# Expert weights of the cross-attention stage: the high and low parts are stored interleaved in blocks of 256 columns, and the loads, splits and matmuls that use them are re-indexed

A Trainium2 kernel in raw Bass, reviewed for correctness before it was run.

## The reference

~~~python
import numpy as np
import jax
import jax.numpy as jnp
def _softmax(x, axis=-1):
    return jax.nn.softmax(x, axis=axis)
def _gelu(x):
    return jax.nn.gelu(x, approximate=True)
def _silu(x):
    return jax.nn.silu(x)
def _sigmoid(x):
    return jax.nn.sigmoid(x)
def _layernorm(x, axis=-1, eps=1e-05):
    m = jnp.mean(x, axis=axis, keepdims=True)
    v = jnp.var(x, axis=axis, keepdims=True)
    return (x - m) / jnp.sqrt(v + eps)
def _scatter_add(tgt, idx, src, axis=0):
    return tgt.at[idx].add(src)
def _segment_sum(src, seg, n):
    return jax.ops.segment_sum(src, seg, n)
kernel_name = 'mk_decoder_postln_d1_seqx_r4_37e981'
def setup_inputs(seed: int=0):
    np.random.seed(seed)
    _w = jnp.asarray
    def _rec_inputs():
        import jax
        import jax.numpy as jnp
        _rk = jax.random.key(seed)
        x = -0.0005207 + 1.001 * jax.random.normal(jax.random.fold_in(_rk, 1), (16, 128, 256), jnp.float32)
        _lenS = 128 - jax.random.randint(jax.random.fold_in(_rk, 7), (16,), 0, max(1, 128 // 4) + 1, jnp.int32)
        _lenS2 = 128 - jax.random.randint(jax.random.fold_in(_rk, 8), (16,), 0, max(1, 128 // 4) + 1, jnp.int32)
        _ctx_512P = jax.random.normal(jax.random.fold_in(_rk, 11), (16, 16, 128), jnp.float32)
        _ctx_512c = jax.random.dirichlet(jax.random.fold_in(_rk, 511), 0.3 * jnp.ones((16,), jnp.float32), (16, 128))
        _ctx_512t = jnp.einsum('bsk,bkd->bsd', _ctx_512c, _ctx_512P)
        _ctx_512t = _ctx_512t * jax.lax.rsqrt(jnp.mean(jnp.square(_ctx_512t)) + 1e-12) * 0.953939
        ctx_512 = 0.502058 + 0.29099 * (_ctx_512t + 0.3 * jax.random.normal(jax.random.fold_in(_rk, 611), (16, 128, 128), jnp.float32))
        itok_BxS2xS_0_7 = jax.random.randint(jax.random.fold_in(_rk, 12), (16, 128, 128), 0, 8, jnp.int32)
        return (x, ctx_512, itok_BxS2xS_0_7)
    x, ctx_512, itok_BxS2xS_0_7 = _rec_inputs()
    def _L0_attn_setup():
        import jax, jax.numpy as jnp
        import numpy as np
        import math
        B, S, D, H, DH = (4, 512, 256, 8, 64)
        SCALE = 1.0 / math.sqrt(DH)
        EPS = 1e-08
        def _xavier(key, shape, gain):
            std = gain * np.sqrt(2.0 / (shape[0] + shape[1]))
            return (jax.random.normal(key, shape, jnp.float32) * std).astype(jnp.float32)
        def _stable_lse(a, b):
            m = jnp.maximum(a, b)
            return m + jnp.log1p(jnp.exp(-jnp.abs(a - b)))
        key = jax.random.key(seed)
        ks = jax.random.split(key, 7)
        return {'x': jax.random.normal(ks[0], (B, S, D), jnp.float32), 'W_q': _xavier(ks[1], (H * DH, D), 0.1), 'W_k': _xavier(ks[2], (H * DH, D), 0.1), 'W_v': _xavier(ks[3], (D, D), 1.0), 'W_alpha_w': jax.random.normal(ks[4], (H * DH, D), jnp.float32) * 0.01, 'W_alpha_b': jnp.ones((H * DH,), jnp.float32), 'W_o': _xavier(ks[5], (D, D), 0.1)}
    _L0_attn_all = _L0_attn_setup()
    _L0_attn_in = {k: v for k, v in _L0_attn_all.items() if k in ('W_q', 'W_k', 'W_v', 'W_alpha_w', 'W_alpha_b', 'W_o')}
    del _L0_attn_all
    def _L0_xattn_setup():
        import jax, jax.numpy as jnp
        import numpy as np
        key = jax.random.key(seed)
        k1, k2, k3, k4, k5 = jax.random.split(key, 5)
        B, K, S, E, I, D = (4, 2, 128, 8, 256, 512)
        x = jax.random.normal(k1, (B, S, I), dtype=jnp.float32)
        weights = jax.random.uniform(k2, (B, K, S), dtype=jnp.float32)
        ensembles = jax.random.randint(k3, (B, K, S), 0, E, dtype=jnp.int64)
        lim1 = float(np.sqrt(6.0 / (D + I)))
        proj_in = jax.random.uniform(k4, (E, D, I), dtype=jnp.float32, minval=-lim1, maxval=lim1)
        proj_out = jax.random.uniform(k5, (E, I, D), dtype=jnp.float32, minval=-lim1, maxval=lim1)
        return {'x': x, 'weights': weights, 'ensembles': ensembles, 'proj_in': proj_in, 'proj_out': proj_out}
    _L0_xattn_all = _L0_xattn_setup()
    _L0_xattn_in = {k: v for k, v in _L0_xattn_all.items() if k in ('proj_in', 'proj_out')}
    del _L0_xattn_all
    def _L0_ffn_setup():
        import jax, jax.numpy as jnp
        import numpy as np
        D_IN, D_HID = (256, 1024)
        def _ternary(key, shape):
            return jax.random.randint(key, shape, -1, 2).astype(jnp.float32)
        def _tlin(x, w, s):
            return jnp.einsum('bsi,oi->bso', x, w) * s
        key = jax.random.key(seed)
        ks = jax.random.split(key, 12)
        inv = lambda fan: 1.0 / np.sqrt(fan).astype(np.float32)
        return {'x': jax.random.normal(ks[0], (4, 512, D_IN), dtype=jnp.float32), 'w1_w': _ternary(ks[1], (D_HID, D_IN)), 'w1_s': jax.random.uniform(ks[2], (D_HID,), dtype=jnp.float32) * inv(D_IN), 'w2_w': _ternary(ks[3], (D_HID, D_IN)), 'w2_s': jax.random.uniform(ks[4], (D_HID,), dtype=jnp.float32) * inv(D_IN), 'h1_w': _ternary(ks[5], (D_HID, D_HID)), 'h1_s': jax.random.uniform(ks[6], (D_HID,), dtype=jnp.float32) * inv(D_HID), 'h2_w': _ternary(ks[7], (D_HID, D_HID)), 'h2_s': jax.random.uniform(ks[8], (D_HID,), dtype=jnp.float32) * inv(D_HID), 'w3_w': _ternary(ks[9], (D_IN, D_HID)), 'w3_s': jax.random.uniform(ks[10], (D_IN,), dtype=jnp.float32) * inv(D_HID)}
    _L0_ffn_all = _L0_ffn_setup()
    _L0_ffn_in = {k: v for k, v in _L0_ffn_all.items() if k in ('w1_w', 'w1_s', 'w2_w', 'w2_s', 'h1_w', 'h1_s', 'h2_w', 'h2_s', 'w3_w', 'w3_s')}
    del _L0_ffn_all
    return {'x': x, 'ctx_512': ctx_512, 'itok_BxS2xS_0_7': itok_BxS2xS_0_7, 'L0_attn_W_q': _L0_attn_in['W_q'], 'L0_attn_W_k': _L0_attn_in['W_k'], 'L0_attn_W_v': _L0_attn_in['W_v'], 'L0_attn_W_alpha_w': _L0_attn_in['W_alpha_w'], 'L0_attn_W_alpha_b': _L0_attn_in['W_alpha_b'], 'L0_attn_W_o': _L0_attn_in['W_o'], 'L0_xattn_proj_in': _L0_xattn_in['proj_in'], 'L0_xattn_proj_out': _L0_xattn_in['proj_out'], 'L0_ffn_w1_w': _L0_ffn_in['w1_w'], 'L0_ffn_w1_s': _L0_ffn_in['w1_s'], 'L0_ffn_w2_w': _L0_ffn_in['w2_w'], 'L0_ffn_w2_s': _L0_ffn_in['w2_s'], 'L0_ffn_h1_w': _L0_ffn_in['h1_w'], 'L0_ffn_h1_s': _L0_ffn_in['h1_s'], 'L0_ffn_h2_w': _L0_ffn_in['h2_w'], 'L0_ffn_h2_s': _L0_ffn_in['h2_s'], 'L0_ffn_w3_w': _L0_ffn_in['w3_w'], 'L0_ffn_w3_s': _L0_ffn_in['w3_s']}
def reference(x, ctx_512, itok_BxS2xS_0_7, L0_attn_W_q, L0_attn_W_k, L0_attn_W_v, L0_attn_W_alpha_w, L0_attn_W_alpha_b, L0_attn_W_o, L0_xattn_proj_in, L0_xattn_proj_out, L0_ffn_w1_w, L0_ffn_w1_s, L0_ffn_w2_w, L0_ffn_w2_s, L0_ffn_h1_w, L0_ffn_h1_s, L0_ffn_h2_w, L0_ffn_h2_s, L0_ffn_w3_w, L0_ffn_w3_s):
    import jax
    import jax.numpy as jnp
    def _L0_attn_ref(x, W_q, W_k, W_v, W_alpha_w, W_alpha_b, W_o):
        import jax, jax.numpy as jnp
        import numpy as np
        import math
        B, S, D, H, DH = (4, 512, 256, 8, 64)
        SCALE = 1.0 / math.sqrt(DH)
        EPS = 1e-08
        def _xavier(key, shape, gain):
            std = gain * np.sqrt(2.0 / (shape[0] + shape[1]))
            return (jax.random.normal(key, shape, jnp.float32) * std).astype(jnp.float32)
        def _stable_lse(a, b):
            m = jnp.maximum(a, b)
            return m + jnp.log1p(jnp.exp(-jnp.abs(a - b)))
        Bx, Sx, _ = x.shape
        q = (x @ W_q.T).reshape(Bx, Sx, H, DH)
        k = (x @ W_k.T).reshape(Bx, Sx, H, DH)
        v = x @ W_v.T
        b = (q * k).sum(-1) * SCALE
        alpha = (x @ W_alpha_w.T + W_alpha_b).reshape(Bx, Sx, H, DH)
        a = -jax.nn.softplus(alpha).sum(-1)
        vs = jnp.sign(v)
        vs = jnp.where(vs == 0, jnp.ones_like(vs), vs)
        vl = jnp.log(jnp.abs(v) + EPS)
        ln0 = b[:, 0]
        nm0 = b[:, 0, :, None] + vl[:, 0, None, :]
        sg0 = jnp.broadcast_to(vs[:, 0, None, :], nm0.shape)
        y0 = (sg0 * jnp.exp(nm0 - ln0[..., None])).sum(-2)
        def step(carry, inp):
            ln, nm, sg = carry
            a_t, b_t, vl_t, vs_t = inp
            ln = _stable_lse(a_t + ln, b_t)
            dec = a_t[..., None] + nm
            new = b_t[..., None] + vl_t[:, None, :]
            m = jnp.maximum(dec, new)
            ssum = sg * jnp.exp(dec - m) + vs_t[:, None, :] * jnp.exp(new - m)
            nsg = jnp.sign(ssum)
            nsg = jnp.where(nsg == 0, jnp.ones_like(nsg), nsg)
            nm = m + jnp.log(jnp.abs(ssum) + EPS)
            y = (nsg * jnp.exp(nm - ln[..., None])).sum(-2)
            return ((ln, nm, nsg), y)
        xs = (jnp.moveaxis(a[:, 1:], 1, 0), jnp.moveaxis(b[:, 1:], 1, 0), jnp.moveaxis(vl[:, 1:], 1, 0), jnp.moveaxis(vs[:, 1:], 1, 0))
        _, ys = jax.lax.scan(step, (ln0, nm0, sg0), xs)
        y = jnp.concatenate([y0[:, None, :], jnp.moveaxis(ys, 0, 1)], axis=1)
        return y @ W_o.T
    def _L0_xattn_ref(x, weights, ensembles, proj_in, proj_out):
        import jax, jax.numpy as jnp
        import numpy as np
        E = proj_in.shape[0]
        h = jax.nn.relu(jnp.einsum('edi,bsi->bsed', proj_in, x))
        o = jnp.einsum('eid,bsed->bsei', proj_out, h)
        onehot = jax.nn.one_hot(ensembles, E, dtype=x.dtype)
        gate = jnp.einsum('bks,bkse->bse', weights, onehot)
        return jnp.einsum('bsei,bse->bsi', o, gate)
    def _L0_ffn_ref(x, w1_w, w1_s, w2_w, w2_s, h1_w, h1_s, h2_w, h2_s, w3_w, w3_s):
        import jax, jax.numpy as jnp
        import numpy as np
        D_IN, D_HID = (256, 1024)
        def _ternary(key, shape):
            return jax.random.randint(key, shape, -1, 2).astype(jnp.float32)
        def _tlin(x, w, s):
            return jnp.einsum('bsi,oi->bso', x, w) * s
        h = jax.nn.silu(_tlin(x, w1_w, w1_s)) * _tlin(x, w2_w, w2_s)
        h = jax.nn.gelu(_tlin(h, h1_w, h1_s), approximate=False)
        h = jax.nn.gelu(_tlin(h, h2_w, h2_s), approximate=False)
        return _tlin(h, w3_w, w3_s)
    x = _layernorm(x + _L0_attn_ref(x, L0_attn_W_q, L0_attn_W_k, L0_attn_W_v, L0_attn_W_alpha_w, L0_attn_W_alpha_b, L0_attn_W_o), axis=-1)
    x = _layernorm(x + _L0_xattn_ref(x, ctx_512, itok_BxS2xS_0_7, L0_xattn_proj_in, L0_xattn_proj_out), axis=-1)
    x = _layernorm(x + _L0_ffn_ref(x, L0_ffn_w1_w, L0_ffn_w1_s, L0_ffn_w2_w, L0_ffn_w2_s, L0_ffn_h1_w, L0_ffn_h1_s, L0_ffn_h2_w, L0_ffn_h2_s, L0_ffn_w3_w, L0_ffn_w3_s), axis=-1)
    return x
_drawn_inputs = setup_inputs
def setup_inputs(seed=0):
    import zlib
    import numpy as np
    out = dict(_drawn_inputs(seed))
    spreads = {'L0_attn_W_alpha_b': (1.0, 0.2)}
    factors = {'L0_attn_W_q': 8.0,
     'L0_attn_W_k': 8.0,
     'L0_ffn_w1_w': 8.0,
     'L0_ffn_w1_s': 8.0,
     'L0_ffn_w2_w': 8.0,
     'L0_ffn_w2_s': 8.0,
     'L0_ffn_h1_w': 8.0,
     'L0_ffn_h1_s': 8.0,
     'L0_ffn_h2_w': 8.0,
     'L0_ffn_h2_s': 8.0,
     'L0_ffn_w3_w': 8.0,
     'L0_ffn_w3_s': 8.0}
    for name, (base, spread) in spreads.items():
        noise = np.random.default_rng([zlib.crc32(name.encode()), seed]).standard_normal(out[name].shape)
        drawn = base * np.exp(spread * noise) if base else spread * noise
        out[name] = jnp.asarray(drawn.astype(out[name].dtype))
    for name, factor in factors.items():
        out[name] = (out[name] * factor).astype(out[name].dtype)
    return out
~~~

## The kernel before

This version passed the check below.

Parts that the change does not touch are left out, as marked.

~~~python
import math
from contextlib import ExitStack
import numpy as np
import concourse.bass as bass
from concourse import mybir
F32 = mybir.dt.float32
F32R = mybir.dt.float32r
I32 = mybir.dt.int32
U16 = mybir.dt.uint16
ALU = mybir.AluOpType
ACT = mybir.ActivationFunctionType
AX_X = mybir.AxisListType.X
RMAX = bass.bass_isa.ReduceOp.max
P = 128
B, S, D = 16, 128, 256
H, DH = 8, 64
HD = H * DH
E, DX = 8, 512
F = 1024
DC, XC, FC = D // P, DX // P, F // P
J = 4
G = B // J
N = J * S
WP = 3 * HD + D
WX = DC * DX + XC * D
WF = 2 * DC * F + 2 * FC * F + FC * D
PIECE = 512
LN_EPS = 1e-5
EPS = 1e-8
SCALE = 1.0 / math.sqrt(DH)
LOWEST = -3.0e38
WARM = 8
VANISH = EPS * 2.0 ** -26
RAISED = 2.0 ** 40
PIECES = WF // PIECE
assert S == P and B * H == P and WF % PIECE == 0 and PIECES == 2 * (2 * 8 + 6)
def decoder_kernel(nc, x, xT, wproj, wo, wv_rows, wo_rows, alpha_b, ctx, itok, wx, wffn, ffn_s, w3_s, out):
    with ExitStack() as stack:
# ... lines 39 to 43 left out
        def at(name, offset, shape, dt=F32):
            return nc.alloc_sbuf_tensor_at(name, [P, *shape], dt, offset=offset)
        def at_r(name, offset, shape):
            return at(name, offset, shape, F32R)
        def both(name, offset, shape):
            return at(name + "_r", offset, shape, F32R), at(name + "_f", offset, shape)
        def sem(name):
            return stack.enter_context(nc.semaphore(name))
        o_x, o_xh, o_xl = region(B * D * 4), region(B * D * 4), region(B * D * 4)
        o_w, o_ha, o_hb = region(WF * 4), region(2 * FC * N * 4), region(2 * FC * N * 4)
        x_tok = at("x_tok", o_x, [B, D])
        xT_hi = at_r("xT_hi", o_xh, [DC, B * S])
        xT_lo = at_r("xT_lo", o_xl, [DC, B * S])
        def small(name, shape, dt=F32):
            return at(name, region(-(-4 * math.prod(shape) // 32) * 32), shape, dt)
# ... lines 59 to 71 left out
        assert base[0] <= 229344
        xs_hi = at_r("xs_hi", o_xh, [B, DC, S])
        xs_lo, x0T = both("xs_lo", o_xl, [B, DC, S])
        wp_hi = at_r("wp_hi", o_w, [DC, WP])
        wp_lo, wp_raw = both("wp_lo", o_w + 14336, [DC, WP])
        wo_hi = at_r("wo_hi", o_w + 28672, [DC, D])
        wo_lo, wo_raw = both("wo_lo", o_w + 30720, [DC, D])
        u_sb = at("u_sb", o_w, [B, D])
        vT_hi = at_r("vT_hi", o_w + 32768, [DC, B * S])
        vT_lo = at_r("vT_lo", o_w + 49152, [DC, B * S])
        ctx_sb = at("ctx_sb", o_w + 65536, [B, S])
        itok_sb = at("itok_sb", o_w + 73728, [B, S], I32)
        vp = at("vp", o_w + 81920, [2, N])
        masked_late = at("masked_late", o_w + 81920, [14, S])
        sgn = at("sgn", o_w + 86016, [N])
        bias_b = at("bias_b", o_w + 88064, [HD])
        q_sb, k_sb, qk, al, sp = (at(n, o_ha + 4096 * i, [2, HD]) for i, n in enumerate(["q_sb", "k_sb", "qk", "al", "sp"]))
        bT, aT, mT, decT, betT, eT, rT, BT, AT = (
            at(n, o_ha + 20480 + 512 * i, [S]) for i, n in enumerate(
                ["bT", "aT", "mT", "decT", "betT", "eT", "rT", "BT", "AT"]))
        b_tok, a_tok = at("b_tok", o_ha + 26112, [B, H]), at("a_tok", o_ha + 26624, [B, H])
        masked = at("masked", o_ha + 27136, [4, S])
        v_size, v_sizes = at("v_size", o_ha + 29184, [N]), at("v_sizes", o_ha + 31232, [G * DC])
        v_rows = at("v_rows", o_w + 32768, [B, D])
        r_now, v_now, n_now, raw_now, mx_now, sg_now, w_row = (
            at(n, o_w + 49152 + 1024 * i, [D]) for i, n in enumerate(
                ["r_now", "v_now", "n_now", "raw_now", "mx_now", "sg_now", "w_row"]))
        r_heads = at("r_heads", o_w + 57344, [H, D])
        w_scratch = at("w_scratch", o_ha, [B, D])
        wx_both = at_r("wx_both", o_hb, [2, 2, WX])
        wx_hi, wx_lo = wx_both[:, 0], wx_both[:, 1]
        wx_raw = at("wx_raw", o_hb + 2 * WX * 4, [2, WX])
        hx_hi = at_r("hx_hi", o_ha, [2, XC, N])
        hx_lo = at_r("hx_lo", o_ha + 2 * XC * N * 4, [2, XC, N])
        wf_hi, wf_raw = both("wf_hi", o_w, [WF])
        xf_hi, xf_wide = both("xf_hi", o_xh, [DC, N])
        xf_lo = at_r("xf_lo", o_xh + 4096, [DC, N])
        s3_b = at("s3_b", o_xh + 8192, [D])
        y_s = at("y_s", o_xh + 9216, [2, D])
        row_halves = at("row_halves", o_xh + 11264, [J, 2, D], U16)
        turned_halves = at("turned_halves", o_stage, [J, 2, DC, S], U16)
        x_turned = at("x_turned", o_xh + 11264, [DC, N])
        silu = at("silu", o_xl, [2, N])
        hf = at("hf", o_xl + 4096, [3, N])
        xn2 = at("xn2", o_xl + 10240, [J, D])
        ha_hi, ha_wide = both("ha_hi", o_ha, [FC, N])
        ha_lo = at_r("ha_lo", o_ha + FC * N * 4, [FC, N])
        hb_hi, hb_wide = both("hb_hi", o_hb, [FC, N])
        hb_lo = at_r("hb_lo", o_hb + FC * N * 4, [FC, N])
        bank = [stack.enter_context(nc.psum_tensor(f"bank{i}", [P, 512], F32)) for i in range(8)]
        v_dram = nc.dram_tensor("v_dram", (B, S, D), F32, kind="Internal").ap()
        r_dram = nc.dram_tensor("r_dram", (P, S, D), F32, kind="Internal").ap()
# ... lines 124 to 270 left out
        IN, OUT = slice(0, DC * DX), slice(DC * DX, WX)
        COLS = {"q": (0, HD), "k": (HD, HD), "a": (2 * HD, HD), "v": (3 * HD, D)}
        UBANK = [bank[i] for i in (1, 2, 4, 5)]
        DBANK = [bank[i] for i in (2, 3, 6, 7)]
# ... lines 275 to 349 left out
                dve.scalar_tensor_tensor(out=r_now[:, :], in0=sg_now[:, :], scalar=EPS, in1=raw_now[:, :],
                                         op0=ALU.mult, op1=ALU.add).then_inc(s_fall_r, 1)
                dve.wait_ge(s_fall_r, t + 1)
            with dve.Fori(0, B) as b:
                dve.wait_ge(s_fall_rin, 16 * S + 16 + 16 + b * 16)
                dve.tensor_reduce(v_rows[:, bass.ds(b, 1)].rearrange("p o d -> p (o d)"), r_heads[:, :, :].rearrange("p h d -> p d h"),
                                  AX_X, ALU.add).then_inc(s_fall_sum, 1)
            dve.wait_ge(s_fall_sum, B + 1)
            row_products(dve, u_sb, v_rows, D)
            dve.memset(c_tok[:, :], 1.0).then_inc(s_c_ok, 1)
            dve.wait_ge(s_c_ok, 2)
        @block.sync
        def _(sp_):
            def load_first(e):
                for i, part in enumerate((IN, OUT)):
                    sp_.dma_start(wx_raw[:, e, part], wx[e, :, part]).then_inc(wx_in[e][i], 16)
            for i, name in enumerate("aqkv"):
                c0, n = COLS[name]
                if name == "a":
                    sp_.dma_start(wp_raw[:, 0, c0:c0 + n], wproj[:, 0, c0:c0 + n]).then_inc(s_wa_in, 16)
                    sp_.dma_start(wp_raw[:, 1, c0:c0 + n], wproj[:, 1, c0:c0 + n]).then_inc(wp_in[i], 16)
                else:
                    sp_.dma_start(wp_raw[:, :, c0:c0 + n], wproj[:, :, c0:c0 + n]).then_inc(wp_in[i], 16)
                if name == "q":
                    sp_.dma_start(bias_b[:, :], alpha_b.partition_broadcast(P)).then_inc(s_bias_in, 16)
                if name == "k":
                    sp_.dma_start(x0T[:, 2:J], xT[:, 2:J]).then_inc(s_x0T_in, 16)
            for g in range(G - 1):
                b = slice(J * g + J, J * g + 2 * J)
                sp_.wait_ge(s_x0T_in, 16 * g + 16)
                sp_.dma_start(x0T[:, b], xT[:, b]).then_inc(s_x0T_in, 16)
                if g == 0:
                    sp_.dma_start(ctx_sb[:, :, :], ctx).then_inc(s_gate_in, 16)
                    sp_.dma_start(itok_sb[:, :, :], itok).then_inc(s_gate_in, 16)
                if g == 1:
                    load_first(0)
            sp_.dma_start(wo_raw[:, :, :], wo).then_inc(s_wo_in, 16)
            sp_.dma_start(x_tok[:, :, :], x.rearrange("b t d -> t b d")).then_inc(s_xtok_in, 16)
            sp_.dma_start(scales[:, :, :], ffn_s).then_inc(s_small_in, 16)
            load_first(1)
            sp_.wait_ge(s_flag_ok, 1)
            plain = sp_.value_load(flag[0:1, 0:1], min_val=0, max_val=1)
            with sp_.If(plain < 1):
                step_path_dma(sp_)
            with sp_.Else():
                sp_.nop()
            def load_expert(e, expert, units):
                sp_.wait_ge(s_up_mm, units * XC)
                sp_.dma_start(wx_raw[:, e, IN], wx[bass.ds(expert, 1), :, IN].rearrange("e p w -> p (e w)")).then_inc(wx_in[e][0], 16)
                sp_.wait_ge(s_down_mm, (units + 2) * J)
                sp_.dma_start(wx_raw[:, e, OUT], wx[bass.ds(expert, 1), :, OUT].rearrange("e p w -> p (e w)")).then_inc(wx_in[e][1], 16)
            load_expert(0, 2, 7)
            def pair(p, last):
                for u in range(8):
                    if not last or u < 6:
                        for i in range(2):
                            n = ((p - 1) * 8 + u) * 2 + i
                            sp_.wait_ge(s_stage_used, n + 1)
                            sp_.dma_start(stage[:, i], wffn[:, bass.ds(n * PIECE, PIECE)]).then_inc(stage_in[i], 16)
                    if u == 0:
                        load_expert(1, p * 2 + 1, p * 8)
                    if u == 4 and not last:
                        load_expert(0, p * 2 + 2, p * 8 + 4)
            pairs_of_experts(sp_, pair)
            sp_.wait_ge(s_up_mm, E * G * XC)
            sp_.dma_start(s3_b[:, :], w3_s.partition_broadcast(P)).then_inc(s_s3_in, 16)
            sp_.wait_ge(s_wide_f, 1)
# ... lines 417 to 437 left out
        def _(pool):
# ... lines 439 to 451 left out
            def low_v(n, g, c):
                pool.wait_ge(s_vhi_ok, n + 1)
                cols = bass.ds(g * N, N)
                pool.tensor_tensor(vT_lo[:, c, cols], vp[:, c], vT_hi[:, c, cols].bitcast(F32), ALU.subtract).then_inc(s_vlo_ok, 1)
            pool.wait_ge(s_xs_lo_ok, 2)
            for j in range(2, J):
                low_half(j)
            def project(g, first, last):
                for j in range(J):
                    t = g * J + j
                    if not first and not last:
                        low_half(t + J)
                    if j < J - 2 or not last:
                        pool.wait_ge(s_k_out, t + 3)
                        pool.wait_ge(s_b_red, t + 1)
                        pool.tensor_tensor(qk[:, j % 2], q_sb[:, j % 2], k_sb[:, j % 2], ALU.mult).then_inc(s_qk_ok, 1)
                    if first:
                        low_half(t + J)
                    at = j - (2 if first else 1)
                    if 0 <= at < DC and not last:
                        low_v(g * DC + at, g, at)
                    elif not first and not last:
                        quarter = (g - 1) * 2 + j // 3
                        pool.wait_ge(s_wxhi_ok, quarter + 1)
                        a = bass.ds(quarter * (WX // 4), WX // 4)
                        pool.tensor_tensor(wx_lo[:, 0, a], wx_raw[:, 0, a], wx_hi[:, 0, a].bitcast(F32), ALU.subtract).then_inc(s_wxlo_ok, 1)
            groups_behind(pool, project)
            pool.wait_ge(s_wo_hi_ok, 1)
            pool.tensor_tensor(wo_lo[:, :, :], wo_raw[:, :, :], wo_hi[:, :, :].bitcast(F32), ALU.subtract).then_inc(s_wo_lo_ok, 1)
            n = (G - 1) * DC
            pool.wait_ge(s_chain, 8)
            low_v(n, G - 1, 0)
            pool.wait_ge(s_res_ok, 2)
            low_v(n + 1, G - 1, 1)
            def ln_rstd(sem_in, sem_out, n, a=slice(0, J)):
                pool.wait_ge(sem_in, n)
                pool.tensor_tensor(rstd[:, a], var_eps[:, a], neghalf[:, a], ALU.pow).then_inc(sem_out, 1)
            def right_added(unit, g, j):
                pool.wait_ge(s_right_ok, unit * J + j + 5)
                row = x_tok[:, g * J + j]
                pool.tensor_tensor(row, right[:, j % 2], row, ALU.add).then_inc(s_row_ok, 1)
            def expert_low(e, n, parts=range(4)):
                for c in parts:
                    pool.wait_ge(s_wxhi_ok, n * 4 + c + 1)
                    a = slice(c * WX // 4, (c + 1) * WX // 4)
                    pool.tensor_tensor(wx_lo[:, e, a], wx_raw[:, e, a], wx_hi[:, e, a].bitcast(F32), ALU.subtract).then_inc(s_wxlo_ok, 1)
            def root(g):
                pool.wait_ge(s_ve_ok, g)
                pool.tensor_tensor(rstd[:, :], var_eps[:, :], neghalf[:, :], ALU.pow).then_inc(s_rstd_ok, 1)
            for half in range(2):
                pool.wait_ge(s_ve_first, half + 1)
                a = slice(half * 2, half * 2 + 2)
                pool.tensor_tensor(rstd[:, a], var_eps[:, a], neghalf[:, a], ALU.pow).then_inc(s_root_first, 1)
            pool.wait_ge(s_again, 1)
            pool.tensor_tensor(rstd_again[:, :], var_eps[:, :], neghalf[:, :], ALU.pow).then_inc(s_again_ok, 1)
            pool.wait_ge(s_xn_ok, J)
            expert_low(1, 1)
            def step(g, further, last):
                for j in range(J):
                    right_added(g * 2, g, j)
# ... lines 512 to 536 left out
            def ffn(g, last, exact):
                if not last:
                    ln_rstd(s_f_ve, s_f_rstd, g + 2)
                if last:
                    for n, part in enumerate((slice(0, 2), slice(2, 3))):
                        pool.wait_ge(s_e_mv, g * J + part.stop)
                        pool.tensor_scalar(neg_mean[:, part], mv[:, part, 0], -1.0, None, ALU.mult).then_inc(s_e_neg, 1)
                        pool.tensor_scalar(var_eps[:, part], mv[:, part, 1], LN_EPS, None, ALU.add).then_inc(s_e_var, 1)
                        ln_rstd(s_e_var, s_e_rstd, n + 1, part)
                    ln_rstd(s_e_ve, s_e_rstd, G, slice(3, 4))
                else:
                    ln_rstd(s_e_ve, s_e_rstd, g + 1)
# ... lines 549 to 551 left out
            with pool.Else():
                groups(pool, ffn, False)
                pool.nop()
        @block.scalar
        def _(act):
# ... lines 557 to 598 left out
            def project(g, first, last):
                for j in range(J):
# ... lines 601 to 614 left out
                        logarithm(t, r)
                        act.wait_ge(s_k_mm, t + 1)
                        act.activation(k_sb[:, r], bank[r * 3 + 2][:, :], ACT.Copy).then_inc(s_k_out, 1)
                    if j == J - 2 and last:
                        exponential(t + 1, 1 - r)
                        logarithm(t + 1, 1 - r)
                    if first:
                        act.wait_ge(s_x0T_in, 32)
                        high_half(t + J)
                    at = j - (2 if first else 1)
                    if 0 <= at < DC and not last:
                        high_v(g * DC + at, g, at)
                    elif not first and not last:
                        for part in wx_in[0]:
                            act.wait_ge(part, 16)
                        a = bass.ds(((g - 1) * 2 + j // 3) * (WX // 4), WX // 4)
                        act.activation(wx_hi[:, 0, a], wx_raw[:, 0, a], ACT.Copy).then_inc(s_wxhi_ok, 1)
                    if j == 0 and last:
                        act.wait_ge(s_wo_in, 16)
                        act.activation(wo_hi[:, :, :], wo_raw[:, :, :], ACT.Copy).then_inc(s_wo_hi_ok, 1)
            groups_behind(act, project)
            def expert_high(e, n, parts=range(4)):
                for c in parts:
                    if c % 2 == 0:
                        act.wait_ge(wx_in[e][c // 2], (n - e) * 8 + 16)
                    a = slice(c * WX // 4, (c + 1) * WX // 4)
                    act.activation(wx_hi[:, e, a], wx_raw[:, e, a], ACT.Copy).then_inc(s_wxhi_ok, 1)
            def copy_u(t):
                act.wait_ge(s_u_mm, t + 1)
                act.activation(u_sb[:, t], UBANK[t % 4][:, 0:D], ACT.Copy).then_inc(s_u_out, 1)
            n = (G - 1) * DC
            def raw_sign(c):
                act.wait_ge(s_v_mm, n + c + 1)
                act.wait_ge(s_v_out, n + 2)
                if c > 0:
                    act.wait_ge(s_vsign_ok, c)
                act.activation(sgn[:, :], bank[6 + c][:, :], ACT.Sign, scale=-1.0).then_inc(s_vraw_ok, 1)
            def sign(c):
                act.wait_ge(s_vraw_ok, c + 1)
                act.wait_ge(s_vlo_ok, n + c + 1)
                act.activation(vp[:, c], sgn[:, :], ACT.Sign, bias=neghalf[:, 0:1]).then_inc(s_vsign_ok, 1)
# ... lines 656 to 674 left out
            def halves_x(g):
                for j in range(J):
                    act.wait_ge(s_xT_mm, g * J + (j if g == 0 else j // 2 * 2 + 1) + 1)
                    act.activation(xT_hi[:, :, bass.ds((g * J + j) * S, S)], x_bank(g, j).rearrange("p (c s) -> p c s", c=DC),
                                   ACT.Copy).then_inc(s_xThi_ok, 1)
            def relu(unit, place, c, b):
                act.wait_ge(s_up_mm, unit * XC + c + 1)
                act.wait_ge(s_down_mm, (unit + 1) * J)
                act.activation(hx_hi[:, place, c], bank[b][:, :], ACT.Relu).then_inc(s_relu_ok, 1)
            def right_half(unit, g, j, expert):
                act.wait_ge(s_gated_ok, unit * J + j + 5)
                act.wait_ge(s_row_ok, unit * J + j + 3)
                gate = gates[:, bass.ds(g * J + j, 1), bass.ds(expert, 1)].rearrange("p b e -> p (b e)")
                act.activation(right[:, j % 2], DBANK[j][:, D:2 * D], ACT.Copy, scale=gate).then_inc(s_right_ok, 1)
            def step(g, front):
                for c in range(XC):
                    relu(g * 2 + 1, 1, c, c % 2)
                    if c > 0:
# ... lines 693 to 697 left out
                    if c == 1 and not front:
                        expert_high(0, 2, (0, 1))
                for c in range(XC):
                    relu(g * 2 + 2, 0, c, c % 2)
                    if c > 0:
# ... lines 703 to 709 left out
            expert_high(1, 1, (2, 3))
            for c in range(XC):
                relu(0, 0, c, 4 + c)
            for g in range(G):
# ... lines 714 to 791 left out
        def _(pe):
            def product(dst, pairs, inc=None):
                for n, (a, b) in enumerate(pairs):
                    mm = pe.matmul(dst, a, b, start=(n == 0), stop=(n == len(pairs) - 1))
                if inc is not None:
                    mm.then_inc(inc, 1)
                return mm
            def three(a_hi, a_lo, b_hi, b_lo):
# ... lines 800 to 809 left out
            def project(t, n):
# ... lines 811 to 814 left out
                for c in range(DC):
                    for i, (x_, w_) in enumerate(((xs_hi, wp_hi), (xs_lo, wp_hi), (xs_hi, wp_lo))):
                        if t == 0:
                            pe.wait_ge(s_wp_lo_ok if i == 2 else s_wp_hi_ok, n * DC + c + 1)
                        mm = pe.matmul(bank[r * 3 + n][:, :], x_[:, t, c], w_[:, c, c0:c0 + cn],
                                       start=(c == 0 and i == 0), stop=(c == DC - 1 and i == 2))
                mm.then_inc((s_a_mm, s_q_mm, s_k_mm)[n], 1)
            pe.wait_ge(s_const_ok, 2)
            for _ in range(WARM):
                pe.matmul(bank[7][:, 0:P], ident[:, :], ident[:, :], start=True, stop=True)
            for c in range(DC):
                for t, i in ((0, 0), (0, 1), (0, 2), (1, 0), (1, 1), (1, 2)):
# ... lines 827 to 833 left out
                    x_, w_ = (xs_lo if i == 1 else xs_hi), (wp_lo if i == 2 else wp_hi)
                    mm = pe.matmul(bank[t * 3][:, :], x_[:, t, c], w_[:, c, 2 * HD:3 * HD], start=(c == 0 and i == 0), stop=(c == DC - 1 and i == 2))
                    if c == DC - 1 and i == 2:
                        mm.then_inc(s_a_mm, 1)
            for n in range(1, 3):
                project(0, n)
# ... lines 840 to 850 left out
            pe.wait_ge(s_v_out, G * DC)
            a, rows = slice(3 * HD + P, 3 * HD + 2 * P), slice(B - J, B)
            for c in range(DC):
                for i, (w_, x_) in enumerate(three(wp_hi[:, c, a], wp_lo[:, c, a], xs_hi[:, rows, c], xs_lo[:, rows, c])):
                    mm = pe.matmul(bank[7][:, :].rearrange("p (j s) -> p j s", j=J), w_, x_, start=(c == 0 and i == 0), stop=(c == DC - 1 and i == 2))
                if c == 0:
                    pe.wait_ge(s_b_red, B + 2)
                    pe.transpose(bank[3][:, 0:P], b_tok[:, :, :].rearrange("p b h -> p (b h)"), ident[:, :]).then_inc(s_ba_T, 1)
            mm.then_inc(s_v_mm, 1)
            def output(t):
                pe.wait_ge(s_u_out, t + 1)
                pe.wait_ge(s_vlo_ok, t // J * DC + DC + 2)
                a = slice(t * S, t * S + S)
                product(UBANK[t % 4][:, 0:D], [pair for c in range(DC) for pair in three(
                    vT_hi[:, c, a], vT_lo[:, c, a], wo_hi[:, c], wo_lo[:, c])], s_u_mm)
# ... lines 866 to 876 left out
            for t in range(10, B):
                output(t)
            def turned_row(g, j):
                pe.wait_ge(s_xn_ok, g * J + j + 1)
                pe.transpose(x_bank(g, j)[:, 0:P], x_tok[:, g * J + j, 0:P], ident[:, :])
                pe.transpose(x_bank(g, j)[:, P:2 * P], x_tok[:, g * J + j, P:2 * P], ident[:, :]).then_inc(s_xT_mm, 1)
            pe.wait_ge(s_c_ok, 1)
            pe.wait_ge(s_u_out, B + 2)
            def turned(g):
                for j in range(J):
                    turned_row(g, j)
            def up(unit, e, g, c, expert, b):
                if c == 0:
                    pe.wait_ge(s_xThi_ok, g * J + J)
                    pe.wait_ge(s_wxlo_ok, expert * 4 + 2)
                wi_hi = wx_hi[:, e, IN].rearrange("p (c d) -> p c d", c=DC)
                wi_lo = wx_lo[:, e, IN].rearrange("p (c d) -> p c d", c=DC)
                if b < 2 and (unit, c) not in ((1, 0), (1, 1)) if isinstance(unit, int) else b < 2:
                    pe.wait_ge(s_hlo_ok, unit * XC + c + 1)
                a, cols = slice(c * P, c * P + P), (slice(g * N, g * N + N) if isinstance(g, int) else bass.ds(g * N, N))
                for i in range(DC):
                    pe.matmul(bank[b][:, :], wi_hi[:, i, a], xT_hi[:, i, cols], start=(i == 0), stop=False)
                    pe.matmul(bank[b][:, :], wi_lo[:, i, a], xT_hi[:, i, cols], start=False, stop=False)
                if c == 0:
                    pe.wait_ge(s_xTlo_ok, g * J + J)
                for i in range(DC):
                    mm = pe.matmul(bank[b][:, :], wi_hi[:, i, a], xT_lo[:, i, cols], start=False, stop=(i == DC - 1))
                mm.then_inc(s_up_mm, 1)
            def down(unit, place, e, j, expert):
                wo_h = wx_hi[:, e, OUT].rearrange("p (c d) -> p c d", c=XC)
                wo_hl = wx_both[:, :, e, OUT].rearrange("p h (c d) -> p h c d", c=XC)
                if j == 0:
                    pe.wait_ge(s_wxlo_ok, expert * 4 + 4)
                pe.wait_ge(s_gated_ok, unit * J + j + 1)
                pe.wait_ge(s_right_ok, unit * J + j + 1)
                a = slice(j * S, j * S + S)
                for c in range(XC):
                    if j == 0:
                        pe.wait_ge(s_hlo_ok, unit * XC + c + 1 + 2)
                    if c > 0:
                        pe.matmul(DBANK[j][:, 0:D], hx_lo[:, place, c, a], wo_h[:, c], start=False, stop=False)
                    mm = pe.matmul(DBANK[j][:, :].rearrange("p (h d) -> p h d", h=2), hx_hi[:, place, c, a], wo_hl[:, :, c],
                                   start=(c == 0), stop=(c == XC - 1))
                    if c == 0:
                        pe.matmul(DBANK[j][:, 0:D], hx_lo[:, place, c, a], wo_h[:, c], start=False, stop=False)
                mm.then_inc(s_down_mm, 1)
            pe.sem_inc(s_down_mm, 2 * J)
            def first_ups():
                pe.wait_ge(s_wxlo_ok, 2)
                w_hi, w_lo = (w[:, 0, IN].rearrange("p (c d) -> p c d", c=DC) for w in (wx_hi, wx_lo))
                for half in range(2):
                    pe.wait_ge(s_xThi_ok, 2 * half + 2)
                    cols = slice(half * 2 * S, half * 2 * S + 2 * S)
                    for i in range(DC):
                        pe.matmul(bank[4][:, cols], w_hi[:, i, 0:P], xT_hi[:, i, cols], start=(half == 0 and i == 0), stop=False)
                        pe.matmul(bank[4][:, cols], w_lo[:, i, 0:P], xT_hi[:, i, cols], start=False, stop=False)
                pe.wait_ge(s_u_out, B + 4)
                for i in range(DC):
                    pe.matmul(bank[5][:, :], w_hi[:, i, P:2 * P], xT_hi[:, i, 0:N], start=(i == 0), stop=False)
                    pe.matmul(bank[5][:, :], w_lo[:, i, P:2 * P], xT_hi[:, i, 0:N], start=False, stop=False)
                pe.wait_ge(s_xTlo_ok, J)
                for c in range(2):
                    for i in range(DC):
                        mm = pe.matmul(bank[4 + c][:, :], w_hi[:, i, c * P:c * P + P], xT_lo[:, i, 0:N], start=False, stop=(i == DC - 1))
                    mm.then_inc(s_up_mm, 1)
            turned(0)
            first_ups()
            for c in range(2, XC):
                up(0, 0, 0, c, 0, 4 + c)
            for n in range(2 * G):
                for c in range(XC):
                    if n % 2 == 0 and n < 2 * G - 2 and c == 3:
                        turned(n // 2 + 1)
                    e, g = ((n + 1) % 2, (n + 1) // 2) if n < 2 * G - 1 else (0, 0)
                    up(n + 1, e, g, c, e if n < 2 * G - 1 else 2, c % 2)
                    down(n, n % 2, n % 2, c, n % 2)
            def norm2_T(n0):
                for j in range(J):
                    pe.wait_ge(s_f_xn, n0 + j + 1)
                    pe.transpose(norm_bank(n0, j)[:, 0:P], xn2[:, j, 0:P], ident[:, :])
                    pe.transpose(norm_bank(n0, j)[:, P:2 * P], xn2[:, j, P:2 * P], ident[:, :]).then_inc(s_f_T, 1)
            def pair(p, last):
                for u in range(8):
                    for c in range(XC):
                        if u == 6 and last and c == 1:
                            pe.wait_ge(s_wide_c, 1)
# ... lines 963 to 975 left out
            def ffn(g, last, exact):
# ... lines 977 to 981 left out
                for m in range(FC):
# ... lines 983 to 988 left out
                    for o, b in ((W1, r), (W2, r + 1)):
                        pe.wait_ge(s_f_hf, g * FC + m + 1)
                        mm = product(bank[b][:, :], [(wf[:, o + c * F + m * P:o + c * F + m * P + P], part[:, c])
                                                     for c in range(DC) for part in x_parts])
                    mm.then_inc(s_f_mm, 1)
                for layer, (o, parts) in enumerate(((H1, a_parts), (H2, b_parts))):
                    for m in range(FC):
# ... lines 996 to 1000 left out
                        for k in range(FC):
                            if m == 0:
# ... lines 1003 to 1006 left out
                                else:
                                    pe.wait_ge(s_l_out, g * 2 * FC + k + 1)
                            for i, part in enumerate(parts):
                                mm = pe.matmul(bank[m % 4][:, :], wf[:, o + k * F + m * P:o + k * F + m * P + P], part[:, k],
                                               start=(k == 0 and i == 0), stop=(k == FC - 1 and i == len(parts) - 1))
                        mm.then_inc(s_f_mm, 1)
                if not last:
                    pe.wait_ge(s_f_xlo if exact else s_f_xhi, (g + 2) * J)
# ... lines 1015 to 1018 left out
                for k, j in order:
                    if j == 0:
                        pe.wait_ge(s_f_lo, g * 3 * FC + 2 * FC + k + 4) if exact else pe.wait_ge(s_l_out, g * 2 * FC + FC + k + 1)
                    a = slice(j * S, j * S + S)
                    for i, part in enumerate(a_parts):
                        mm = pe.matmul(bank[4 + j][:, 0:D], part[:, k, a], wf[:, W3 + k * D:W3 + k * D + D],
                                       start=(k == 0 and i == 0), stop=(k == FC - 1 and i == len(a_parts) - 1))
                    if k == FC - 1:
                        mm.then_inc(s_e_y, 1)
            with pe.If(wide < 1):
                groups(pe, ffn, True)
# ... lines 1030 to 1036 left out
        def _(dve):
# ... lines 1038 to 1179 left out
            dve.tensor_tensor(AT[:, :], AT[:, :], rT[:, :], ALU.mult).then_inc(s_A_ok, 1)
            def means_first(part):
                for j in part:
                    dve.wait_ge(s_bn_ok, j + 1)
                    dve.sem_inc(s_bn_tick, 1)
                    dve.bn_aggr(mv[:, j], bn[:, j]).then_inc(s_mv_ok, 1)
                dve.wait_ge(s_mv_ok, part[-1] + 1)
                a = slice(part[0], part[-1] + 1)
                dve.tensor_scalar(var_eps[:, a], mv[:, a, 1], LN_EPS, None, ALU.add).then_inc(s_ve_first, 1)
# ... lines 1189 to 1211 left out
            def rest():
# ... lines 1213 to 1216 left out
                def halves_x(g):
                    for j in range(J):
                        dve.wait_ge(s_xThi_ok, g * J + (j if isinstance(g, int) and g == 0 else j // 2 * 2 + 1) + 1)
                        cols = bass.ds((g * J + j) * S, S)
                        dve.tensor_tensor(xT_lo[:, :, cols], x_bank(g, j).rearrange("p (c s) -> p c s", c=DC),
                                          xT_hi[:, :, cols].bitcast(F32), ALU.subtract).then_inc(s_xTlo_ok, 1)
                def low(unit, place, c, b):
                    dve.wait_ge(s_relu_ok, unit * XC + c + 1)
                    dve.scalar_tensor_tensor(out=hx_lo[:, place, c], in0=bank[b][:, :], scalar=0.0, in1=hx_hi[:, place, c].bitcast(F32),
                                             op0=ALU.max, op1=ALU.subtract).then_inc(s_hlo_ok, 1)
                def gated(unit, g, j, expert, back=J):
                    dve.wait_ge(s_down_mm, unit * J + j + 1 + 2 * J)
                    dve.wait_ge(s_gated_ok, unit * J + j + 1)
# ... lines 1230 to 1286 left out
                def norm2_low(n0):
                    for j in range(J):
                        dve.wait_ge(s_f_xhi, n0 + j + 1)
                        src = norm_bank(n0, j).rearrange("p (c s) -> p c s", c=DC)
                        cols = slice(j * S, j * S + S)
                        dve.tensor_tensor(xf_lo[:, :, cols], src, xf_hi[:, :, cols].bitcast(F32), ALU.subtract).then_inc(s_f_xlo, 1)
                def pair(p, last):
                    for u in range(8):
# ... lines 1295 to 1326 left out
                def ffn(g, last, exact):
                    for n in range(3 * FC):
# ... lines 1329 to 1357 left out
                        if n == 2 * FC + 1 and not last and exact:
                            for j in range(J):
                                dve.wait_ge(s_f_xhi, (g + 1) * J + j + 1)
                                cols = slice(j * S, j * S + S)
                                dve.tensor_tensor(xf_lo[:, :, cols], x_turned[:, :, cols], xf_hi[:, :, cols].bitcast(F32), ALU.subtract).then_inc(s_f_xlo, 1)
                    def scaled_y(j):
                        dve.wait_ge(s_e_y, g * J + j + 1)
# ... lines 1365 to 1370 left out
                    def stats(j):
# ... lines 1372 to 1375 left out
                        dve.bn_stats(bn[:, j], row).then_inc(s_e_bn, 1)
                    def means(part):
                        for j in part:
                            dve.wait_ge(s_e_bn, g * J + j + 1)
                            dve.sem_inc(s_bn_tick, 1)
                            dve.bn_aggr(mv[:, j], bn[:, j]).then_inc(s_e_mv, 1)
                        if not last or part[-1] == J - 1:
                            dve.wait_ge(s_e_mv, g * J + part[-1] + 1)
                            a = slice(part[0], part[-1] + 1)
                            dve.tensor_scalar(var_eps[:, a], mv[:, a, 1], LN_EPS, None, ALU.add).then_inc(s_e_ve, 1)
                    def scaled(part, n):
                        dve.wait_ge(s_e_rstd, n)
                        for j in part:
# ... lines 1389 to 1454 left out
def kernel(**inputs):
# ... lines 1456 to 1459 left out
    for name, array in laid_out(inputs).items():
        arrays[f"in_{name}"] = array
        args.append(nc.dram_tensor(f"in_{name}", array.shape, mybir.dt.from_np(array.dtype), kind="ExternalInput").ap())
    args.append(nc.dram_tensor("out_0", (B, S, D), F32, kind="ExternalOutput").ap())
# ... lines 1464 to 1466 left out
~~~

## The change

Each expert weight is split into a rounded high part and a remainder, and the down projection multiplies one activation tile by both in a single 512-column matmul. The change stores the two parts side by side, per expert and per 256-column block, so that the moving operand of that matmul is one contiguous run and not two runs 16 KiB apart. The raw weights are still loaded over the place of the low part and the subtraction stays in place. Loads, quarter-wise splits and the up-projection slices are rewritten for the new `[2, 2 * XC, 2, D]` shape, and all semaphores stay as they were.

~~~diff
--- before.py
+++ after.py
@@ -97,11 +97,10 @@
             at(n, o_w + 49152 + 1024 * i, [D]) for i, n in enumerate(
                 ["r_now", "v_now", "n_now", "raw_now", "mx_now", "sg_now", "w_row"]))
         r_heads = at("r_heads", o_w + 57344, [H, D])
         w_scratch = at("w_scratch", o_ha, [B, D])
-        wx_both = at_r("wx_both", o_hb, [2, 2, WX])
-        wx_hi, wx_lo = wx_both[:, 0], wx_both[:, 1]
-        wx_raw = at("wx_raw", o_hb + 2 * WX * 4, [2, WX])
+        wx_both, wx_room = both("wx_both", o_hb, [2, 2 * XC, 2, D])
+        wx_hi, wx_lo, wx_raw = wx_both[:, :, :, 0], wx_both[:, :, :, 1], wx_room[:, :, :, 1]
         hx_hi = at_r("hx_hi", o_ha, [2, XC, N])
         hx_lo = at_r("hx_lo", o_ha + 2 * XC * N * 4, [2, XC, N])
         wf_hi, wf_raw = both("wf_hi", o_w, [WF])
         xf_hi, xf_wide = both("xf_hi", o_xh, [DC, N])
@@ -361,9 +360,9 @@
         @block.sync
         def _(sp_):
             def load_first(e):
                 for i, part in enumerate((IN, OUT)):
-                    sp_.dma_start(wx_raw[:, e, part], wx[e, :, part]).then_inc(wx_in[e][i], 16)
+                    sp_.dma_start(wx_raw[:, e, i * XC:i * XC + XC], wx[e, :, part].rearrange("p (b d) -> p b d", d=D)).then_inc(wx_in[e][i], 16)
             for i, name in enumerate("aqkv"):
                 c0, n = COLS[name]
                 if name == "a":
                     sp_.dma_start(wp_raw[:, 0, c0:c0 + n], wproj[:, 0, c0:c0 + n]).then_inc(s_wa_in, 16)
@@ -394,11 +393,11 @@
             with sp_.Else():
                 sp_.nop()
             def load_expert(e, expert, units):
                 sp_.wait_ge(s_up_mm, units * XC)
-                sp_.dma_start(wx_raw[:, e, IN], wx[bass.ds(expert, 1), :, IN].rearrange("e p w -> p (e w)")).then_inc(wx_in[e][0], 16)
+                sp_.dma_start(wx_raw[:, e, 0:XC], wx[bass.ds(expert, 1), :, IN].rearrange("e p (b d) -> p (e b) d", d=D)).then_inc(wx_in[e][0], 16)
                 sp_.wait_ge(s_down_mm, (units + 2) * J)
-                sp_.dma_start(wx_raw[:, e, OUT], wx[bass.ds(expert, 1), :, OUT].rearrange("e p w -> p (e w)")).then_inc(wx_in[e][1], 16)
+                sp_.dma_start(wx_raw[:, e, XC:2 * XC], wx[bass.ds(expert, 1), :, OUT].rearrange("e p (b d) -> p (e b) d", d=D)).then_inc(wx_in[e][1], 16)
             load_expert(0, 2, 7)
             def pair(p, last):
                 for u in range(8):
                     if not last or u < 6:
@@ -472,9 +471,9 @@
                         low_v(g * DC + at, g, at)
                     elif not first and not last:
                         quarter = (g - 1) * 2 + j // 3
                         pool.wait_ge(s_wxhi_ok, quarter + 1)
-                        a = bass.ds(quarter * (WX // 4), WX // 4)
+                        a = bass.ds(quarter * 2, 2)
                         pool.tensor_tensor(wx_lo[:, 0, a], wx_raw[:, 0, a], wx_hi[:, 0, a].bitcast(F32), ALU.subtract).then_inc(s_wxlo_ok, 1)
             groups_behind(pool, project)
             pool.wait_ge(s_wo_hi_ok, 1)
             pool.tensor_tensor(wo_lo[:, :, :], wo_raw[:, :, :], wo_hi[:, :, :].bitcast(F32), ALU.subtract).then_inc(s_wo_lo_ok, 1)
@@ -492,9 +491,9 @@
                 pool.tensor_tensor(row, right[:, j % 2], row, ALU.add).then_inc(s_row_ok, 1)
             def expert_low(e, n, parts=range(4)):
                 for c in parts:
                     pool.wait_ge(s_wxhi_ok, n * 4 + c + 1)
-                    a = slice(c * WX // 4, (c + 1) * WX // 4)
+                    a = slice(2 * c, 2 * c + 2)
                     pool.tensor_tensor(wx_lo[:, e, a], wx_raw[:, e, a], wx_hi[:, e, a].bitcast(F32), ALU.subtract).then_inc(s_wxlo_ok, 1)
             def root(g):
                 pool.wait_ge(s_ve_ok, g)
                 pool.tensor_tensor(rstd[:, :], var_eps[:, :], neghalf[:, :], ALU.pow).then_inc(s_rstd_ok, 1)
@@ -626,9 +625,9 @@
                         high_v(g * DC + at, g, at)
                     elif not first and not last:
                         for part in wx_in[0]:
                             act.wait_ge(part, 16)
-                        a = bass.ds(((g - 1) * 2 + j // 3) * (WX // 4), WX // 4)
+                        a = bass.ds(((g - 1) * 2 + j // 3) * 2, 2)
                         act.activation(wx_hi[:, 0, a], wx_raw[:, 0, a], ACT.Copy).then_inc(s_wxhi_ok, 1)
                     if j == 0 and last:
                         act.wait_ge(s_wo_in, 16)
                         act.activation(wo_hi[:, :, :], wo_raw[:, :, :], ACT.Copy).then_inc(s_wo_hi_ok, 1)
@@ -636,9 +635,9 @@
             def expert_high(e, n, parts=range(4)):
                 for c in parts:
                     if c % 2 == 0:
                         act.wait_ge(wx_in[e][c // 2], (n - e) * 8 + 16)
-                    a = slice(c * WX // 4, (c + 1) * WX // 4)
+                    a = slice(2 * c, 2 * c + 2)
                     act.activation(wx_hi[:, e, a], wx_raw[:, e, a], ACT.Copy).then_inc(s_wxhi_ok, 1)
             def copy_u(t):
                 act.wait_ge(s_u_mm, t + 1)
                 act.activation(u_sb[:, t], UBANK[t % 4][:, 0:D], ACT.Copy).then_inc(s_u_out, 1)
@@ -888,24 +887,24 @@
             def up(unit, e, g, c, expert, b):
                 if c == 0:
                     pe.wait_ge(s_xThi_ok, g * J + J)
                     pe.wait_ge(s_wxlo_ok, expert * 4 + 2)
-                wi_hi = wx_hi[:, e, IN].rearrange("p (c d) -> p c d", c=DC)
-                wi_lo = wx_lo[:, e, IN].rearrange("p (c d) -> p c d", c=DC)
+                wi_hi = wx_hi[:, e, 0:XC].rearrange("p (c b) d -> p c b d", c=DC)
+                wi_lo = wx_lo[:, e, 0:XC].rearrange("p (c b) d -> p c b d", c=DC)
                 if b < 2 and (unit, c) not in ((1, 0), (1, 1)) if isinstance(unit, int) else b < 2:
                     pe.wait_ge(s_hlo_ok, unit * XC + c + 1)
-                a, cols = slice(c * P, c * P + P), (slice(g * N, g * N + N) if isinstance(g, int) else bass.ds(g * N, N))
+                a, cols = (c // 2, slice(c % 2 * P, c % 2 * P + P)), (slice(g * N, g * N + N) if isinstance(g, int) else bass.ds(g * N, N))
                 for i in range(DC):
-                    pe.matmul(bank[b][:, :], wi_hi[:, i, a], xT_hi[:, i, cols], start=(i == 0), stop=False)
-                    pe.matmul(bank[b][:, :], wi_lo[:, i, a], xT_hi[:, i, cols], start=False, stop=False)
+                    pe.matmul(bank[b][:, :], wi_hi[:, i, a[0], a[1]], xT_hi[:, i, cols], start=(i == 0), stop=False)
+                    pe.matmul(bank[b][:, :], wi_lo[:, i, a[0], a[1]], xT_hi[:, i, cols], start=False, stop=False)
                 if c == 0:
                     pe.wait_ge(s_xTlo_ok, g * J + J)
                 for i in range(DC):
-                    mm = pe.matmul(bank[b][:, :], wi_hi[:, i, a], xT_lo[:, i, cols], start=False, stop=(i == DC - 1))
+                    mm = pe.matmul(bank[b][:, :], wi_hi[:, i, a[0], a[1]], xT_lo[:, i, cols], start=False, stop=(i == DC - 1))
                 mm.then_inc(s_up_mm, 1)
             def down(unit, place, e, j, expert):
-                wo_h = wx_hi[:, e, OUT].rearrange("p (c d) -> p c d", c=XC)
-                wo_hl = wx_both[:, :, e, OUT].rearrange("p h (c d) -> p h c d", c=XC)
+                wo_h = wx_hi[:, e, XC:2 * XC]
+                wo_hl = wx_both[:, e, XC:2 * XC].rearrange("p c h d -> p c (h d)")
                 if j == 0:
                     pe.wait_ge(s_wxlo_ok, expert * 4 + 4)
                 pe.wait_ge(s_gated_ok, unit * J + j + 1)
                 pe.wait_ge(s_right_ok, unit * J + j + 1)
@@ -914,31 +913,31 @@
                     if j == 0:
                         pe.wait_ge(s_hlo_ok, unit * XC + c + 1 + 2)
                     if c > 0:
                         pe.matmul(DBANK[j][:, 0:D], hx_lo[:, place, c, a], wo_h[:, c], start=False, stop=False)
-                    mm = pe.matmul(DBANK[j][:, :].rearrange("p (h d) -> p h d", h=2), hx_hi[:, place, c, a], wo_hl[:, :, c],
+                    mm = pe.matmul(DBANK[j][:, :], hx_hi[:, place, c, a], wo_hl[:, c],
                                    start=(c == 0), stop=(c == XC - 1))
                     if c == 0:
                         pe.matmul(DBANK[j][:, 0:D], hx_lo[:, place, c, a], wo_h[:, c], start=False, stop=False)
                 mm.then_inc(s_down_mm, 1)
             pe.sem_inc(s_down_mm, 2 * J)
             def first_ups():
                 pe.wait_ge(s_wxlo_ok, 2)
-                w_hi, w_lo = (w[:, 0, IN].rearrange("p (c d) -> p c d", c=DC) for w in (wx_hi, wx_lo))
+                w_hi, w_lo = (w[:, 0, 0:XC].rearrange("p (c b) d -> p c b d", c=DC) for w in (wx_hi, wx_lo))
                 for half in range(2):
                     pe.wait_ge(s_xThi_ok, 2 * half + 2)
                     cols = slice(half * 2 * S, half * 2 * S + 2 * S)
                     for i in range(DC):
-                        pe.matmul(bank[4][:, cols], w_hi[:, i, 0:P], xT_hi[:, i, cols], start=(half == 0 and i == 0), stop=False)
-                        pe.matmul(bank[4][:, cols], w_lo[:, i, 0:P], xT_hi[:, i, cols], start=False, stop=False)
+                        pe.matmul(bank[4][:, cols], w_hi[:, i, 0, 0:P], xT_hi[:, i, cols], start=(half == 0 and i == 0), stop=False)
+                        pe.matmul(bank[4][:, cols], w_lo[:, i, 0, 0:P], xT_hi[:, i, cols], start=False, stop=False)
                 pe.wait_ge(s_u_out, B + 4)
                 for i in range(DC):
-                    pe.matmul(bank[5][:, :], w_hi[:, i, P:2 * P], xT_hi[:, i, 0:N], start=(i == 0), stop=False)
-                    pe.matmul(bank[5][:, :], w_lo[:, i, P:2 * P], xT_hi[:, i, 0:N], start=False, stop=False)
+                    pe.matmul(bank[5][:, :], w_hi[:, i, 0, P:2 * P], xT_hi[:, i, 0:N], start=(i == 0), stop=False)
+                    pe.matmul(bank[5][:, :], w_lo[:, i, 0, P:2 * P], xT_hi[:, i, 0:N], start=False, stop=False)
                 pe.wait_ge(s_xTlo_ok, J)
                 for c in range(2):
                     for i in range(DC):
-                        mm = pe.matmul(bank[4 + c][:, :], w_hi[:, i, c * P:c * P + P], xT_lo[:, i, 0:N], start=False, stop=(i == DC - 1))
+                        mm = pe.matmul(bank[4 + c][:, :], w_hi[:, i, 0, c * P:c * P + P], xT_lo[:, i, 0:N], start=False, stop=(i == DC - 1))
                     mm.then_inc(s_up_mm, 1)
             turned(0)
             first_ups()
             for c in range(2, XC):
~~~

## The check

The check is the build for the chip, then a run in the instruction-level simulator with its race detector on. The run must end, and the outputs must be finite and agree with the reference within bounds. The ways it can end:

A. it passes
B. a data race: two accesses to the same memory (SBUF, PSUM or DRAM) that nothing orders, a PSUM bank conflict among them
C. a semaphore race: a wait that different increments can meet, or an increment or clear that is not ordered with a wait and can change what the wait sees
D. deadlock or hang: instructions wait on each other for ever, whether the build finds the cycle, the simulator stops, or the run times out
E. NaN or inf turns up in an output or on the way
F. wrong values: finite, but they differ from the reference by more than the check allows
G. a read of memory that was never written or still holds another tile's data, or an access out of bounds
H. the build refuses the kernel: no space, an operand or instruction that the hardware rules do not allow, or a check of the builder such as low-precision accumulation
I. the chip stops the program with an error

## The review, before the run

**Size and aliasing.** `WX` = 2·512 + 4·256 = 2048. The old `wx_both` held 2·2·2048 = 8192 floats per partition. The new one holds 2·8·2·256 = 8192 floats, so it still fills the 32 KiB region at `o_hb`. `both` returns the F32R view first and the F32 view second, so `wx_both, wx_room` have the intended types. `wx_raw` covers exactly the bytes of `wx_lo`, as before, so Pool's subtraction stays element-for-element in place.

**Column map, up projection.** `IN` is columns 0–1023, which are blocks 0–3. The old slice was row chunk `i` of 512, columns `c*P`. That is block `2i + c//2` at offset `(c%2)*128`. `"p (c b) d -> p c b d"` with `c=DC` gives b = 2, and `wi_hi[:, i, a[0], a[1]]` selects that block and offset. In `first_ups` only c = 0 and 1 occur, and both lie in b = 0. Safe.

**Column map, down projection.** `OUT` is blocks 4–7, one per `c`. `wo_hl[:, c]` is 256 high columns followed by 256 low ones, contiguous. `DBANK[j][:, :]` therefore receives the high product in 0:256 and the low product in 256:512, as the old `p h d` view did. The 512 fp32 columns fill one bank, and the start/stop flags are unchanged.

**Quarters.** `WX // 4` = 512 columns = 2 blocks, so `slice(2 * c, 2 * c + 2)` is the same quarter. Quarters 0 and 1 are `IN`, and 2 and 3 are `OUT`. This agrees with `wx_in[e][c // 2]` and with the waits `expert * 4 + 2` and `expert * 4 + 4`. In `project`, g is 1 or 2 and j is 0 or 3, so `quarter` runs 0–3. The dynamic start is at most 6, and 6 + 2 = 8 is in bounds.

**Loads against readers.** The IN load of `load_expert` writes only the low halves of blocks 0–3, after `s_up_mm` reaches `units * XC`. For `load_expert(0, 2, 7)` that is 28 up results, units 0–6, and unit 6 is the last to use expert 0. The OUT load waits for 9·J on `s_down_mm`; 2·J come from `pe.sem_inc`, which leaves downs 0–6. A down still running during the IN load reads blocks 4–7. Even as bounding ranges, bytes 1–8 KiB and 8–16 KiB of the expert do not meet.

**ACT against Pool against PE.** ACT writes the high half of quarter c after the load's semaphore. Pool waits for `s_wxhi_ok` and writes the low half of the same quarter. PE waits for `s_wxlo_ok`, which covers both. While Pool works on quarter c, ACT may work on c+1; the quarters are disjoint 4 KiB ranges, so interleaving brings no overlap. The old expert's high half is not overwritten until the new load arrives, and that load waited for PE.

**Reuse by the FFN.** `hb_hi` now lies over expert slot 0 and `hb_lo` over slot 1, where before they lay over the high and the low parts. Hidden activations are produced from FFN matmuls, which follow every expert matmul in PE order. Both slots are finished by then.

**Operand forms.** ACT and Pool receive `[P, 2, 256]` patterns with step 512; patterns of this rank already occur, as in `wo_lo[:, :, :]` and the `xT_hi` writes. The partition remains dim 0. The rounding and subtraction see the same values, so numerics do not change. Every element read was written first.

**Least trust.** The dynamic load `"e p (b d) -> p (e b) d"` merges a size-one `e` with `b`, and its destination is no longer foldable to two dimensions. The old `"e p w -> p (e w)"` merged a size-one dim in the same way. Static strided three-dimensional loads exist for `wp_raw`. About 32 data descriptors per engine is far below the limit. A leftout line still using the old shape is the other residual risk.

A 0.91, B 0.02, C 0.01, D 0.01, E 0.005, F 0.015, G 0.01, H 0.015, I 0.005

Forecast: A.

## The result

The version passed the check. It also gave the right result on a Trainium2 chip.

## Which parts matter

Each of these was run through the same check:

- the change without its part at lines 398 to 476 (from `sp_.dma_start(wx_raw[:, e, IN], wx[bass.ds(expert, 1), :, IN].rearrang`) of the kernel before: was refused by the build ("IndexError: slice (Some(0), Some(1024), None) for dimension 2 is out of range [0, 8] for [128, 2, 8, 256] /   line 1463, in kernel: decoder_kernel(nc, *args) /   line 360, in decoder_kernel: @block.sync")
- the change without its part at lines 640 to 899 (from `a = slice(c * WX // 4, (c + 1) * WX // 4)`) of the kernel before: was refused by the build ("IndexError: slice (Some(0), Some(512), None) for dimension 2 is out of range [0, 8] for [128, 2, 8, 256] /   line 1463, in kernel: decoder_kernel(nc, *args) /   line 554, in decoder_kernel: @block.scalar")
- the change without its part at lines 926 to 940 (from `w_hi, w_lo = (w[:, 0, IN].rearrange("p (c d) -> p c d", c=DC) for w in`) of the kernel before: was refused by the build ("IndexError: slice (Some(0), Some(1024), None) for dimension 2 is out of range [0, 8] for [128, 2, 8, 256] /   line 790, in decoder_kernel: @block.tensor /   line 942, in _: first_ups()")

## Why

The change is a permutation of one 32 KiB region. It holds because every printed reader and writer was moved by the same map and the order between them does not depend on the map.

**Space.** `[2, 2 * XC, 2, D]` is 2·8·2·256 = 8192 floats per partition, as was `[2, 2, WX]` with `WX` = 2048. One expert takes 16 KiB, and each block is 1 KiB of high part followed by 1 KiB of low part. `wx_raw` and `wx_lo` are two dtype views of the same bytes, as before, so `wx_lo[:, 0, a], wx_raw[:, 0, a]` still subtracts in place.

**Indices.** The old up slice began at column 512·i + 128·c, which is block 2i + c//2 at offset 128·(c%2). `"p (c b) d -> p c b d"` with `a[0], a[1]` gives that place. Swapping `c` and `b` in the pattern would stay in range and exchange blocks 1 and 2. The likely end is wrong values (not run).

**Down operand.** `"p c h d -> p c (h d)"` joins h (step 256) with d, so `wo_hl[:, c]` is 256 high columns and then 256 low ones. They land in 0:256 and 256:512 of `DBANK[j]`, which the old `p h d` view also gave, and the `hx_lo` products, one per `c`, still add into `0:D`. The 512 fp32 columns are one bank, the limit in the Trainium skill's PSUM page.

**Loads over live data.** `sp_.wait_ge(s_up_mm, units * XC)` with units = 7 is 28 results, units 0 to 6; unit 6 is the last with expert 0. The IN load then touches only bytes 1 to 8 KiB of slot 0. Unit 6's downs may still read bytes 8 to 16 KiB. The OUT load waits for 36 on `s_down_mm`: 8 from `pe.sem_inc(s_down_mm, 2 * J)` and 28 from downs 0 to 6. A layout that mixed IN and OUT blocks would have lost this separation of ranges, though the exact bytes of different blocks would still differ.

**Split order.** Old quarters of 512 columns are now two blocks, 4 KiB. ACT waits for `wx_in[e][c // 2]`, Pool for `s_wxhi_ok`, and PE for `s_wxlo_ok` at `expert * 4 + 2` or `+ 4`. ACT working ahead on the next quarter stays outside Pool's range. Counts did not change.

**DMA counts.** `wx_in` is awaited at multiples of 16. The second load on one semaphore is issued only after PE consumed the first, so two loads never share it in flight.

**What the runs decide.** Three runs with a part left out were all refused with an IndexError, because an old slice such as 0:1024 or 0:512 exceeds the new dimension of 8. They show that those groups of edits are needed, and that a stale static slice of this kind is caught at build. They say nothing of an index that is wrong but in range, nor of the ordering. The `load_first`, `expert_low` and `down` edits and the quarter in ACT's `project` were in none of the parts left out. The steady loop in `pairs_of_experts` and the reuse by `hb_hi` and `hb_lo` are partly in unprinted lines; there the pass is the evidence.

## On a chip

The version also gave the right result on a Trainium2 chip, so one matter left open is timing that this run did not meet. For the weight loads the code waits for full multiples of 16 before reading, and the Trainium skill's page "DMA: Bandwidth & Descriptors" says only the full increment means that all data has landed.

## The review in hindsight

The forecast was right. The deciding steps were the two column maps, "That is block `2i + c//2` at offset `(c%2)*128`" and the `DBANK` placement, with the count of 28 and 36 that keeps the partial reload off live blocks. The byte ranges, "1–8 KiB and 8–16 KiB of the expert do not meet", closed the place where interleaving could have created a new overlap.

One step was firmer than its support. "Both slots are finished by then", for the FFN's use of `hb_hi` and `hb_lo`, rests on PE order, yet much of the FFN and of the last pair is left out. The old layout had the same aliasing at region level, and the pass bears the claim out, but the printed lines alone do not prove it.

The residual worry about a left-out line with the old shape is answered by the pass of the whole version; for static slices past the new dimension the build also guards, since the three stale-slice runs were each refused.

## What to carry to other kernels

When a layout is permuted, write the old flat column as a formula and check each new index against it, in-range swaps above all. Out-of-range static slices were refused by the build here; no run tested a wrong index that stays in range. Then redo the byte ranges of every partial reload against the reads still running, since interleaving can join ranges that used to be apart. Before keeping semaphore counts, check whether the units they count, here quarters of 512 columns, still cover the same data.
